# A change to a kernel

A Trainium2 kernel in raw Bass. Each change is traced through the code before it is run; then its result is given, and at the end why.

## The inputs

From the reference program:

~~~python
kernel_name = 'mk_flamingo_gated_d4_seqx_r8_97fbf6'
~~~

The reference program's inputs, by name, type and shape:

~~~text
x: float32 [2, 512, 128]
ctx_1024: float32 [2, 77, 128]
mask_1x1xSxS2_bk1: bool [1, 1, 512, 77]
mask_BxSx1_ik1: int32 [2, 512, 1]
g_xattn: float32 [4]
g_ffn: float32 [4]
L0_xattn_Wq: float32 [128, 128]
L0_xattn_Wk: float32 [128, 128]
L0_xattn_Wv: float32 [128, 128]
L0_xattn_Wp: float32 [128, 128]
L0_xattn_bp: float32 [128]
L0_xattn_lq1: float32 [4]
L0_xattn_lk1: float32 [4]
L0_xattn_lq2: float32 [4]
L0_xattn_lk2: float32 [4]
L0_xattn_subln_w: float32 [8]
L0_ffn_router_w: float32 [128, 8]
L0_ffn_w1: float32 [8, 128, 512]
L0_ffn_w2: float32 [8, 512, 128]
L1_xattn_Wq: float32 [128, 128]
L1_xattn_bq: float32 [128]
L1_xattn_Wk: float32 [128, 128]
L1_xattn_bk: float32 [128]
L1_xattn_Wv: float32 [128, 128]
L1_xattn_bv: float32 [128]
L1_xattn_Wo: float32 [128, 128]
L1_xattn_bo: float32 [128]
L1_ffn_W_r: float32 [128, 128]
L1_ffn_W_k: float32 [128, 128]
L1_ffn_W_v: float32 [128, 128]
L1_ffn_mu_r: float32 [128]
L1_ffn_mu_k: float32 [128]
L2_xattn_Wq: float32 [128, 128]
L2_xattn_bq: float32 [128]
L2_xattn_Wk: float32 [128, 128]
L2_xattn_bk: float32 [128]
L2_xattn_Wv: float32 [128, 128]
L2_xattn_bv: float32 [128]
L2_xattn_Wo: float32 [128, 128]
L2_xattn_bo: float32 [128]
L2_ffn_router_w: float32 [8, 128]
L2_ffn_router_bias: float32 [8]
L2_ffn_sw1: float32 [128, 256]
L2_ffn_sw3: float32 [128, 256]
L2_ffn_sw2: float32 [256, 128]
L2_ffn_ew1: float32 [8, 128, 128]
L2_ffn_ew2: float32 [8, 128, 128]
L3_xattn_Wq: float32 [128, 128]
L3_xattn_bq: float32 [128]
L3_xattn_Wk: float32 [128, 128]
L3_xattn_bk: float32 [128]
L3_xattn_Wv: float32 [128, 128]
L3_xattn_bv: float32 [128]
L3_xattn_Wo: float32 [128, 128]
L3_xattn_bo: float32 [128]
L3_ffn_mosa_router_w: float32 [128, 8]
L3_ffn_mosa_wqkv: float32 [128, 8, 192]
L3_ffn_mosa_wo: float32 [512, 128]
L3_ffn_dense_wqkv: float32 [128, 8, 192]
L3_ffn_dense_wo: float32 [512, 128]
~~~

## The kernel

This version passes the check below. Parts that the changes do not touch are left out, as marked.

~~~python
from contextlib import ExitStack
import numpy as np
import concourse.bass as bass
from concourse import mybir
F32 = mybir.dt.float32
I32 = mybir.dt.int32
U8 = mybir.dt.uint8
ALU = mybir.AluOpType
ACT = mybir.ActivationFunctionType
AX = mybir.AxisListType
D = 128
B = 2
T = 512
N = B * T
NT = N // 128
TB = T // 128
SK = 77
E = 8
CAP = N // E
F = 512
EPS = 1e-5
# ... lines 22 to 25 left out
        dict(layer=2, nsub=2, nh=8, qd=64, mrow=64, scale=8 ** -0.5),
        dict(layer=3, nsub=2, nh=4, qd=64, mrow=64, scale=128 ** -0.5)]
for _c in ATTN:
    _c["rows"] = _c["nh"] * SK
    _c["chunks"] = [(c, min(128, _c["rows"] - c)) for c in range(0, _c["rows"], 128)]
NHD = 8
HP = 64
ROT = 32
SEL = T // 8
def signals(c):
# ... lines 36 to 47 stand in the diff
    at, out = 0, {}
    for name, w in widths:
        out[name] = (at, at + w)
        at += w
    out["_"] = at
    return out
CONST = columns(("ident", 128), ("center", 128), ("tri", 128), ("ones", 128), ("mean", 1),
                ("head8", 16), ("head8mean", 16), ("block8", 128), ("firstw", 64), ("slot0", 64),
# ... lines 56 to 111 left out
def build(nc, A, out):
    with ExitStack() as ctx:
        sems = {}
        def S(name):
            if name not in sems:
                sems[name] = ctx.enter_context(nc.semaphore(name))
            return sems[name]
        def sb(name, shape, dt=F32):
            return ctx.enter_context(nc.sbuf_tensor(name, shape, dt))
        PS = ctx.enter_context(nc.psum_tensor("PS", [128, 8, 512], F32))
# ... lines 122 to 147 left out
        mask3f = sb("mask3", [128, N])
        mask3 = mask3f[:].bitcast(I32)
        def C(name, p=128):
            lo, hi = CONST[name]
            return cst[0:p, lo:hi]
# ... lines 153 to 155 left out
        def V(name, p=128, j=None):
            lo, hi = COLS[name]
            return cols[0:p, lo:hi] if j is None else cols[0:p, lo + j:lo + j + 1]
# ... lines 159 to 161 left out
        ident = C("ident")
        sq = sb("sq", [128, B, T])
        xc = sb("xc", [128, B, T])
        veps = sb("veps", [128, B, TB])
        rstd = sb("rstd", [128, B, TB])
        mhalf = sb("mhalf", [128, 64])
        hp = sb("hp", [128, B, T + 1])
        h = [hp[:, b, 1:T + 1] for b in range(B)]
        tg = sb("tg", [128, 8])
        small = sb("small", [128, 16])
# ... lines 172 to 185 stand in the diff
        G = OT[:].rearrange("p b z t -> p b (z t)")
        qf = OT[:, 0]
        den4 = sb("den4", [32, 4, T])
        den = den4[0:8]
        rec = sb("rec", [128, B, TB, 32])
        att = sb("att", [128, B, T])
        rms = sb("rms", [128, B, 64])
        rmsr = sb("rmsr", [128, B, TB, 16])
        yb = sb("yb", [128, B, T])
        keep = wmoe[:, E * F:E * F + 5 * T].rearrange("p (c t) -> p c t", c=5)
        mbias = sb("mbias", [128, TB, SK])
        sm = wmoe[:, 0:4 * 308].rearrange("p (n k) -> p n k", n=2)
        pool_iota = sb("pool_iota", [128, 1024])
# ... lines 199 to 202 left out
        eo = sb("eo", [128, 2, 128])
        destb = sq[:].rearrange("p b t -> p (b t)")
        gateb = xc[:].rearrange("p b t -> p (b t)")
        kf = sb("kf", [SK, B, 128])
# ... lines 207 to 213 stand in the diff
        GT = [[sq[:, 0, :], sq[:, 1, :], xc[:, 0, :], xc[:, 1, :]], [PT[:, q, :] for q in range(4)]]
        xg = att[:, 0, :]
        sqk = OT[0:64, 0]
        spv = OT[0:64, 1]
        spp = att[0:64, 1, :]
        spo = yb[0:64, 0, :]
        sdiff = yb[0:64, 1, :]
# ... lines 221 to 231 left out
        loads = [[("xT", x[:]), ("const", cst[:])],
# ... lines 233 to 235 left out
                 [("wa2", wa2[:]), ("minus1", keys[64:72, 0:half_]), ("maskr", maskr[:]), ("maskq", maskq[:]),
                  ("mask3", mask3)],
                 [("sw13", sw13[:]), ("sw2", sw2[:]), ("ew1", wlate[:, 0:1024]), ("ew2", wlate[:, 1024:2048])],
                 [("wa3", wa3[:]), ("minus2", keys[64:68, half_:half_ + 16 * SK])],
                 [("const3", cst3[:]), ("wd", wd[:]), ("wod", wod[:]), ("wom", wom[:])],
                 [("wm", wm[:])]]
        lot = {name: n for n, group in enumerate(loads) for name, _ in group}
        @block.sync
        def _(sp):
# ... lines 245 to 251 stand in the diff
                    elif len(shape) == 4:
                        src = src.rearrange("p (a b c) -> p a b c", a=shape[1], b=shape[2])
                    sp.dma_start(dst, src).then_inc(S(f"loaded_{n}"), 16)
            for b in range(B):
                sp.wait_ge(S("x_ready"), 2 * 8 + b + 1 - 2)
                sp.dma_start(out[:, b * T:(b + 1) * T], x[:, b * T:(b + 1) * T]).then_inc(S("stored"), 16)
            sp.wait_ge(S("stored"), 16 * B)
# ... lines 259 to 261 left out
        class Chain:
            def __init__(self, eng, name):
                self.eng, self.name, self.n = eng, name, 0
            def __call__(self, ins):
                self.n += 1
                ins.then_inc(S(self.name), 1)
# ... lines 268 to 270 left out
        def _(pe):
            def mm(o, l, r, start=True, stop=True):
                return nc.tensor.matmul(o, l, r, start=start, stop=stop, skip_group_check=True)
            def layernorm(i):
                for b in range(B):
# ... lines 276 to 279 left out
                    else:
                        pe.wait_ge(S("x_ready"), k - 2)
                    mm(PS[:, 2 * b, :], C("center"), xb[b]).then_inc(S("ln_centered"), 1)
# ... lines 283 to 288 left out
                for b in range(B):
                    k = 2 * i + b + 1
                    pe.wait_ge(S("ln_rstd"), k)
                    for t in range(TB):
                        last = nc.tensor.transpose(PS[:, 2 * b + 1, t * 128:(t + 1) * 128],
                                                   rstd[:, b, t:t + 1].to_broadcast([128, 128]), ident)
                    last.then_inc(S("ln_bcast"), 1)
            def attention(a, i, w, kbias):
                c = ATTN[a]
# ... lines 298 to 304 stand in the diff
                              ctxr[:, :, 0:SK])
                last.then_inc(s_("keys"), 1)
                for b in range(B):
                    if b == 1:
                        pe.wait_ge(s_("v_placed"), before(a, "v_placed") + 1)
                    for j, (c0, m) in enumerate(chunks):
# ... lines 311 to 314 left out
                    last.then_inc(s_("values"), 1)
                layernorm(i)
                pe.wait_ge(s_("k_placed"), before(a, "k_placed") + 1)
                for b in range(B):
                    pe.wait_ge(S("ln_h"), 2 * i + b + 1)
                    if a == 0:
                        mm(PS[:, 4 + b, :], w[:, 0, :], h[b]).then_inc(s_("query"), 1)
                    else:
                        if b == 1:
                            pe.wait_ge(s_("v_placed"), before(a, "v_placed") + 2)
                        for s in range(nsub):
                            mm(PS[0:qd, 4 + 2 * b + s, :], w[:, 0, s * qd:(s + 1) * qd], h[b]).then_inc(s_("query"), 1)
# ... lines 327 to 332 stand in the diff
                        pe.wait_ge(s_("k_built"), before(a, "k_built") + nsub * (b + 1))
                        pe.wait_ge(s_("q_placed"), before(a, "q_placed") + nsub * (b + 1))
                    for t in range(TB):
                        n = TB * u + t
# ... lines 337 to 355 stand in the diff
                    pe.wait_ge(s_("max_placed"), before(a, "max_placed") + u + 1)
                    def pv(j):
                        g = u * nc_ + j
                        m = chunks[j][1]
                        pe.wait_ge(s_("p_masked" if a == 1 else "probs"), before(a, "p_masked" if a == 1 else "probs") + g + 1)
                        if j == 0 and u > 0:
                            pe.wait_ge(s_("o_taken"), before(a, "o_taken") + u)
                        last = mm(PS[0:64 + nh, 6, :], VA[a][0:m, b, s % 2, j, :], PT[0:m, g % 4, :],
                                  start=(j == 0), stop=(j == nc_ - 1))
                        last.then_inc(s_("weighed"), 1)
                    for j, (c0, m) in enumerate(chunks):
# ... lines 367 to 412 stand in the diff
                for b in range(B):
                    pe.wait_ge(S("ln_h"), 2 + b + 1)
                    for t in range(TB):
                        n = b * TB + t
                        nc.tensor.transpose(PS[:, 4 + b, t * 128:(t + 1) * 128], h[b][:, t * 128:(t + 1) * 128], ident)
# ... lines 418 to 421 left out
                mm(PS[:, 7, 0:64], C("ones"), rt[:, 4, :], start=False).then_inc(S("moe_cum"), 1)
# ... lines 423 to 455 left out
                def combine(e):
                    pe.wait_ge(S("moe_eo"), e + 1)
                    pe.wait_ge(S("moe_GT"), e + 1)
                    for k in range(2):
                        last = mm(PS[:, 2 + k, :], eo[:, e % 2, :], G[:, e % 2, k * 512:(k + 1) * 512],
                                  start=(e == 0), stop=(e == E - 1))
                    last.then_inc(S("moe_combined"), 1)
# ... lines 463 to 470 left out
            def linear():
# ... lines 472 to 499 left out
                for b in range(B):
                    pe.wait_ge(S("lin_att"), b + 1)
                    mm(PS[:, 6 + b, :], wa1[:, 3, :], att[:, b, :]).then_inc(S("lin_proj"), 1)
            def rwkv():
                layernorm(3)
                arrived(pe, "wf1")
                for b in range(B):
                    pe.wait_ge(S("mix_in"), 2 * b + 1)
                    mm(PS[:, 4 + 2 * b, :], wf1[:, 0, :], xc[:, b, :]).then_inc(S("mix_up"), 1)
                    pe.wait_ge(S("mix_in"), 2 * b + 2)
                    mm(PS[:, 5 + 2 * b, :], wf1[:, 1, :], sq[:, b, :]).then_inc(S("mix_up"), 1)
                for b in range(B):
                    pe.wait_ge(S("mix_k2"), b + 1)
                    mm(PS[:, 2 * b, :], wf1[:, 2, :], att[:, b, :]).then_inc(S("mix_v"), 1)
            def experts():
# ... lines 515 to 523 left out
                def ups(n):
                    j, b = divmod(n, 2)
                    if n >= 2:
                        pe.wait_ge(S("ex_act"), n - 1)
                        pe.wait_ge(S("ex_prod"), n - 1)
                    if j < 2:
                        mm(PS[:, 2 + n % 2, :], sw13[:, 0, j * 128:(j + 1) * 128], h[b]).then_inc(S("ex_up"), 1)
                        mm(PS[:, 4 + n % 2, :], sw13[:, 1, j * 128:(j + 1) * 128], h[b]).then_inc(S("ex_up"), 1)
# ... lines 532 to 538 stand in the diff
                    pe.wait_ge(S("ex_prod"), n + 1)
                    w = sw2[:, j, :] if j < 2 else ew2[:, j - 2, :]
                    mm(PS[:, b, :], w, PTB[:, n % 4, :], start=(j == 0), stop=(j == 9)).then_inc(S("ex_down"), 1)
                ups(0)
                for n in range(1, 21):
# ... lines 544 to 553 left out
            def final_layer():
# ... lines 555 to 570 left out
                pe.wait_ge(S("pool_set"), POOL_SET["last"])
# ... lines 572 to 587 left out
                def maxima(u):
                    pe.wait_ge(S("d_max"), u + 1)
                    if u > 1:
                        pe.wait_ge(S("d_rec"), u - 1)
                    for t in range(TB):
                        last = nc.tensor.transpose(PS[0:1, 7, t * 128:(t + 1) * 128], mxd[:, u % 2, t:t + 1], ident)
                    last.then_inc(S("d_max_row"), 1)
                def dens(u):
                    pe.wait_ge(S("d_taken"), u + 1)
                    pe.wait_ge(S("d_max_placed"), min(u + 2, 16))
                    for t in range(TB):
                        last = mm(PS[:, 7, t:t + 1], denr[0:1, u % 2, t * 128:(t + 1) * 128], C("ones", 1)[:, 0:1])
                    last.then_inc(S("d_dens"), 1)
                def shifted(u, k):
# ... lines 602 to 730 left out
        def _(act):
            A_ = nc.scalar.activation
            def layernorm(i):
                for b in range(B):
                    act.wait_ge(S("ln_centered"), 2 * i + b + 1)
                    A_(sq[:, b, :], PS[:, 2 * b, :], ACT.Square).then_inc(S("ln_act"), 1)
                    nc.scalar.copy(xc[:, b, :], PS[:, 2 * b, :]).then_inc(S("ln_act"), 1)
            def attention(a, i, kbias, obias, kfunc, qbias):
                c = ATTN[a]
                nsub, nh, qd, mr = c["nsub"], c["nh"], c["qd"], c["mrow"]
                s_ = lambda n: S("at_" + n)
                act.wait_ge(s_("keys"), before(a, "keys") + 1)
                for s in range(nsub):
                    src = PS[0:qd, 4 + s // 2, (s % 2) * 154:(s % 2) * 154 + 154]
                    dst = kT[0:qd, s, :]
                    if a > 0:
                        last = A_(dst, src, kfunc, bias=V(kbias, qd, s))
                    else:
# ... lines 749 to 754 stand in the diff
                            act.wait_ge(s_("query"), before(a, "query") + b + 1)
                            nc.scalar.copy(QA[0:qd, b, s, :],
                                           PS[s * qd:(s + 1) * qd, 4 + b, :]).then_inc(s_("q_placed"), 1)
                        else:
                            act.wait_ge(s_("query"), before(a, "query") + nsub * b + s + 1)
                            A_(QA[0:qd, b, s, :], PS[0:qd, 4 + 2 * b + s, :], ACT.Identity,
# ... lines 761 to 769 stand in the diff
                        if g >= 4:
# ... lines 771 to 782 stand in the diff
                    act.wait_ge(S("moe_logits"), b + 1)
                    nc.scalar.copy(htok[:, b * TB:(b + 1) * TB, :],
                                   PS[:, 4 + b, :].rearrange("p (t f) -> p t f", t=TB)).then_inc(S("moe_htok"), 1)
                act.wait_ge(S("moe_diff"), 1)
                A_(rt[:, 2, :], rt[:, 1, :], ACT.Exp).then_inc(S("moe_exp"), 1)
                act.wait_ge(S("moe_slots"), 1)
                for k in range(2):
                    nc.scalar.copy(destb[:, k * 512:(k + 1) * 512], PS[:, 4 + k, :]).then_inc(S("moe_bcopied"), 1)
                act.wait_ge(S("moe_slots"), 2)
                for k in range(2):
                    nc.scalar.copy(gateb[:, k * 512:(k + 1) * 512], PS[:, 6 + k, :]).then_inc(S("moe_bcopied"), 1)
                for e in range(E):
# ... lines 795 to 797 left out
                    A_(hid[:, e % 2, :], PS[:, 4 + e % 2, :], ACT.Gelu_apprx_tanh).then_inc(S("moe_gelu"), 1)
            def linear():
                layernorm(2)
                for b in range(B):
                    act.wait_ge(S("lin_num"), b + 1)
                    nc.scalar.copy(yb[:, b, :], PS[:, 2 * b, :]).then_inc(S("lin_numc"), 1)
                for b in range(B):
                    act.wait_ge(S("lin_proj"), b + 1)
                    act.wait_ge(S("lin_att"), b + 1)
                    A_(yb[:, b, :], PS[:, 6 + b, :], ACT.Identity, bias=V("bo1")).then_inc(S("lin_y"), 1)
            def rwkv():
                layernorm(3)
                for b in range(B):
                    act.wait_ge(S("mix_up"), 2 * b + 1)
                    A_(yb[:, b, :], PS[:, 4 + 2 * b, :], ACT.Sigmoid).then_inc(S("mix_act"), 1)
                    act.wait_ge(S("mix_up"), 2 * b + 2)
                    A_(PTB[:, b, :], PS[:, 5 + 2 * b, :], ACT.Relu).then_inc(S("mix_act"), 1)
            def experts():
                layernorm(5)
                act.wait_ge(S("ex_logits"), 1)
                A_(rt[:, 0, :], PS[:, 6, 0:64], ACT.Sigmoid).then_inc(S("ex_sig"), 1)
                for n in range(20):
# ... lines 820 to 826 stand in the diff
                        act.wait_ge(S("ex_prod"), n - 3)
                    A_(PTB[:, 4 + n % 4, :], PS[:, 2 + n % 2, :],
                       ACT.Silu if n < 4 else ACT.Gelu).then_inc(S("ex_act"), 1)
            def final_layer():
                layernorm(7)
                act.wait_ge(S("sp_cleared"), 1)
                for b in range(B):
                    act.wait_ge(S("sp_router"), b + 1)
                    nc.scalar.copy(wk[32 * b:32 * b + 8, :], PS[0:8, 4 + b, :]).then_inc(S("sp_work"), 1)
# ... lines 836 to 853 left out
                for u in range(NU):
                    r, z = divmod(u, 2)
                    act.wait_ge(S("d_max_row"), u + 1)
                    nc.scalar.copy(QK[64:65, r % 2, z, :], PS[0:1, 7, :]).then_inc(S("d_max_placed"), 1)
                    for k in range(4):
# ... lines 859 to 862 left out
                        A_(PTB[:, g % 8, k * 128:512], PS[:, 4 + g % 2, k * 128:512], ACT.Exp,
                           scale=HP ** -0.5).then_inc(S("d_probs"), 1)
                        if k == 0 and z == 0 and r + 1 < NU // 2:
                            pair(r + 1)
                for b in range(B):
# ... lines 868 to 870 left out
                    nc.scalar.copy(xg, PS[:, 2, :]).then_inc(S("sp_x"), 1)
                    for q in range(4):
                        act.wait_ge(S("sp_turned"), 4 * b + q + 1)
                        nc.scalar.copy(GT[b][q], PS[:, 4 + q % 2, :]).then_inc(S("sp_GT"), 1)
# ... lines 875 to 877 left out
                    for j in range(2):
                        nc.scalar.copy(sqk[:, j, :], PS[64 * j:64 * j + 64, 0, :]).then_inc(S("sp_qk_placed"), 1)
# ... lines 880 to 882 left out
                    nc.scalar.copy(spv[:, 0, :], PS[0:64, 3, :]).then_inc(S("sp_v_placed"), 1)
                    if b:
                        act.wait_ge(S("sp_factor"), b)
                    A_(sps[:, 0, :], PS[0:64, 4, 0:8], ACT.Sigmoid).then_inc(S("sp_gate"), 1)
                    act.wait_ge(S("sp_diff"), b + 1)
                    A_(spp, sdiff, ACT.Exp, scale=HP ** -0.5).then_inc(S("sp_p"), 1)
                    act.wait_ge(S("sp_pT"), b + 1)
                    nc.scalar.copy(spv[:, 1, :], PS[0:64, 2, :]).then_inc(S("sp_pT_placed"), 1)
                    act.wait_ge(S("sp_o"), b + 1)
                    nc.scalar.copy(spo, PS[0:64, 3, :]).then_inc(S("sp_o_placed"), 1)
            arrived(act, "cols")
            A_(tg[:], V("g"), ACT.Tanh).then_inc(S("gates"), 1)
            act.wait_ge(S("lam_dots"), 2)
            A_(small[:, 2:4], small[:, 0:2], ACT.Exp).then_inc(S("gates"), 1)
# ... lines 897 to 905 left out
        def _(dve):
            link = Chain(dve, "dve_own")
            v = nc.vector
            def layernorm(i):
                for b in range(B):
                    dve.wait_ge(S("ln_var"), 2 * i + b + 1)
                    v.tensor_scalar(veps[:, b, :], PS[:, 2 * b + 1, 0:TB], EPS, None, ALU.add).then_inc(S("ln_veps"), 1)
                for b in range(B):
# ... lines 914 to 916 left out
                    v.tensor_tensor(h[b], xc[:, b, :], PS[:, 2 * b + 1, :], ALU.mult).then_inc(S("ln_h"), 1)
            def widen(dst, src, width):
                n = src.shape[2]
                return v.tensor_copy(dst.rearrange("p (t n w) -> p t n w", t=TB, n=n),
                                     src.unsqueeze(3).to_broadcast([128, TB, n, width]))
            def residual(b, gate):
                v.scalar_tensor_tensor(xb[b], yb[:, b, :], tg[:, gate:gate + 1], xb[b], ALU.mult,
                                       ALU.add).then_inc(S("x_ready"), 1)
            def attention(a, i, layer):
                c = ATTN[a]
                nsub, nh, qd = c["nsub"], c["nh"], c["qd"]
                chunks = c["chunks"]
# ... lines 929 to 931 left out
                for b in range(B):
                    dve.wait_ge(s_("values"), before(a, "values") + b + 1)
# ... lines 934 to 942 left out
                    last.then_inc(s_("v_placed"), 1)
                layernorm(i)
                units = [(b, s) for b in range(B) for s in range(nsub)]
                def maxima(u):
                    b, s = units[u]
                    for t in range(TB):
                        n = TB * u + t
                        dve.wait_ge(s_("scores"), before(a, "scores") + n + 1)
                        nb = c["rows"] // 308
                        src = PS[:, 2 * (n % 2):2 * (n % 2) + nb, 0:308].rearrange("p j (h k) -> p j h k", k=SK)
                        if a == 1:
                            dst = sm[:, n % 2, :].rearrange("p (j h k) -> p j h k", j=2, k=SK)
                            for j in range(2):
                                ins = v.tensor_tensor(dst[:, j], src[:, j],
                                                      mbias[:, t, :].unsqueeze(1).to_broadcast([128, 4, SK]), ALU.add)
                            link(ins)
                            src = dst
# ... lines 960 to 1009 stand in the diff
                link(v.tensor_tensor(v3(tmp), v3(vals), m.unsqueeze(2).to_broadcast([128, 8, 8]), ALU.is_equal))
                link(v.tensor_tensor(tmp, tmp, C("firstw"), ALU.mult))
                link(v.tensor_reduce(m, v3(tmp), AX.X, ALU.max))
                link(v.tensor_tensor(v3(out_), v3(tmp), m.unsqueeze(2).to_broadcast([128, 8, 8]), ALU.is_equal))
            v3 = lambda t: t.rearrange("p (t e) -> p t e", e=8)
            def moe():
# ... lines 1016 to 1023 left out
                for t in range(1, NT):
                    ins = v.tensor_tensor(rt[:, 4, t * 8:t * 8 + 8], rt[:, 4, t * 8 - 8:t * 8], rt[:, 3, t * 8 - 8:t * 8],
# ... lines 1026 to 1028 left out
                ins.then_inc(S("moe_prefix"), 1)
# ... lines 1030 to 1040 left out
                dve.wait_ge(S("pool_set"), POOL_SET["iota"])
# ... lines 1042 to 1061 left out
            def linear():
# ... lines 1063 to 1066 left out
                v.tensor_copy(vs[:], PS[0:SK, 4, 256:512].rearrange("p (b f) -> p b f", b=B)).then_inc(S("lin_kf"), 1)
# ... lines 1068 to 1071 left out
                v.tensor_tensor(ksh[:], PS[:, 5, 256:288].rearrange("p (b f) -> p b f", b=B),
                                C("head8").unsqueeze(1).to_broadcast([128, B, 16]), ALU.mult).then_inc(S("lin_kvm"), 1)
                for b in range(B):
                    dve.wait_ge(S("lin_q"), b + 1)
                    link(v.tensor_scalar(qf[:, b, :], PS[:, 6 + b, :], V("bq1"), 8 ** -0.5, ALU.add, ALU.mult))
                    v.tensor_scalar(qf[:, b, :], qf[:, b, :], 0.0, 1e-6, ALU.max, ALU.add).then_inc(S("lin_qf"), 1)
                for b in range(B):
# ... lines 1079 to 1081 left out
                    widen(xc[:, b, :], rmsr[:, b, :, :], 8).then_inc(S("lin_rec"), 1)
                for b in range(B):
                    dve.wait_ge(S("lin_bcast"), b + 1)
                    dve.wait_ge(S("lin_numc"), b + 1)
                    v.tensor_tensor(att[:, b, :], yb[:, b, :], PS[:, 2 * b + 1, :], ALU.mult).then_inc(S("lin_att"), 1)
# ... lines 1087 to 1089 left out
            def rwkv():
                layernorm(3)
                for b in range(B):
                    dve.wait_ge(S("ln_h"), 2 * 3 + b + 1)
                    for mu, dst in ((0, xc), (1, sq)):
                        link(v.tensor_scalar(dst[:, b, :], hp[:, b, 0:T], small[:, 6 + mu:7 + mu], None, ALU.mult))
                        v.scalar_tensor_tensor(dst[:, b, :], h[b], V("mur" if mu == 0 else "muk"), dst[:, b, :],
                                               ALU.mult, ALU.add).then_inc(S("mix_in"), 1)
# ... lines 1098 to 1137 left out
            def final_layer():
# ... lines 1139 to 1147 left out
                def maxima(u):
                    dve.wait_ge(S("d_scores"), u + 1)
                    link(v.tensor_tensor(PS[:, 0:4, 384:512], PS[:, 0:4, 384:512],
                                         C3("causal").unsqueeze(1).to_broadcast([128, 4, 128]), ALU.add))
                    for t in range(TB):
                        ins = v.tensor_reduce(mxd[:, u % 2, t:t + 1], PS[:, t, (3 - t) * 128:512], AX.X, ALU.max)
                    ins.then_inc(S("d_max"), 1)
# ... lines 1155 to 1202 left out
                for t in range(1, TB):
                    ins = v.tensor_tensor(selT[:, 1, t * 16:t * 16 + 16], selT[:, 1, t * 16 - 16:t * 16],
# ... lines 1205 to 1207 left out
                ins.then_inc(S("sp_prefix"), 1)
# ... lines 1209 to 1219 left out
                for b in range(B):
# ... lines 1221 to 1230 left out
                    v.tensor_tensor(sqk[0:32, :, :], sqk[0:32, :, :], trig[:, 2:4, :], ALU.add).then_inc(S("sp_roped"), 1)
# ... lines 1232 to 1246 left out
                    for z in range(2):
                        ins = v.tensor_tensor(
# ... lines 1249 to 1252 left out
                    ins.then_inc(S("sp_zs"), 1)
                    for q in range(4):
# ... lines 1255 to 1257 left out
                        widen(wide[:, n % 2, :], recd[:, b, :, 2 * q:2 * q + 2], 64).then_inc(S("d_wide"), 1)
# ... lines 1259 to 1262 left out
                    v.scalar_tensor_tensor(xb[b], PS[:, 6 + b, :], tg[:, 7:8], xb[b], ALU.mult,
                                           ALU.add).then_inc(S("x_ready"), 1)
            arrived(dve, "cols", "const")
            link(v.tensor_tensor(small[:, 8:12], V("lq1"), V("lk1"), ALU.mult))
            v.tensor_reduce(small[:, 0:1], small[:, 8:12], AX.X, ALU.add).then_inc(S("lam_dots"), 1)
            dve.wait_ge(S("lam_dots"), 1)
            link(v.tensor_tensor(small[:, 8:12], V("lq2"), V("lk2"), ALU.mult))
            v.tensor_reduce(small[:, 1:2], small[:, 8:12], AX.X, ALU.add).then_inc(S("lam_dots"), 1)
# ... lines 1271 to 1281 left out
            dve.wait_ge(S("pool_set"), POOL_SET["keep"])
            attention(1, 4, 2)
            experts()
            dve.wait_ge(S("pool_set"), POOL_SET["mask3"])
# ... lines 1286 to 1288 left out
        def _(pool):
            g = nc.gpsimd
            def layernorm(i):
                for b in range(B):
                    pool.wait_ge(S("ln_veps"), 2 * i + b + 1)
# ... lines 1294 to 1304 stand in the diff
                        g.tensor_tensor(KA[a][0:qd, b, s, :].rearrange("p (n k) -> p n k", k=SK),
                                        kT[0:qd, s, b * SK:(b + 1) * SK].unsqueeze(1).to_broadcast([qd, nh, SK]),
                                        km.unsqueeze(2).to_broadcast([qd, nh, SK]), ALU.mult).then_inc(s_("k_built"), 1)
                layernorm(i)
                if a == 0:
                    for b in range(B):
                        pool.wait_ge(s_("rms_eps"), before(a, "rms_eps") + b + 1)
                        g.tensor_tensor(rmsr[:, b, :, :], rms[:, b, :].rearrange("p (t n) -> p t n", t=TB),
                                        mhalf[:].rearrange("p (t n) -> p t n", t=TB), ALU.pow).then_inc(s_("rms_r"), 1)
            def final_layer():
                layernorm(7)
                g.memset(VD[:, :, :, 64:65], 1.0).then_inc(S("pool_set"), 1)
                pool.wait_ge(S("pool_set"), POOL_SET["last"] - 1)
                g.memset(QK[64:65, :, 2:4, :], -1.0).then_inc(S("pool_set"), 1)
                for r in range(B * NHD // 2):
                    pool.wait_ge(S("d_raw"), 4 * (r + 1))
                    g.tensor_tensor(QK[0:32, r % 2, :, :], QK[0:32, r % 2, :, :],
                                    C3("ropec", 0, 32).unsqueeze(1).to_broadcast([32, 4, T]),
                                    ALU.mult).then_inc(S("d_roped"), 1)
                    pool.wait_ge(S("d_roped"), 2 * r + 1)
# ... lines 1325 to 1333 stand in the diff
                    for z in range(2):
                        last = g.tensor_copy(VA[a][:, b, z, :, 64:64 + nh], C(one).rearrange("p (c n) -> p c n", n=nh))
                        last.then_inc(S("pool_set"), 1)
            attention(0, 0)
            g.iota(pool_iota[:], [[1, 1024]], base=0, channel_multiplier=0,
                   allow_small_or_imprecise_dtypes=True).then_inc(S("pool_set"), 1)
# ... lines 1340 to 1342 left out
            g.tensor_scalar(keep, maskr[:], -1.0, 1.0, ALU.mult, ALU.add).then_inc(S("pool_set"), 1)
            g.tensor_scalar(mbias[:], maskq[:], NEG, None, ALU.mult).then_inc(S("pool_set"), 1)
            g.tensor_copy(mask3f[:], mask3).then_inc(S("pool_set"), 1)
# ... lines 1346 to 1351 left out
def layout(i):
    f = np.float32
    A = {}
# ... lines 1355 to 1402 left out
    A["mask3"] = np.tile(i["mask_BxSx1_ik1"].reshape(1, N), (128, 1))
    A.update(constants())
    return {k_: np.ascontiguousarray(a) for k_, a in A.items()}
def kernel(**inputs):
# ... lines 1407 to 1410 left out
    A = {k: nc.dram_tensor(k + "_dram", a.shape, mybir.dt.from_np(a.dtype), kind="ExternalInput").ap()
# ... lines 1412 to 1417 left out
~~~

## The check

Each version is built for the chip and then run in the instruction-level simulator with its race detector on. The run must end, and the outputs must be finite and agree with the reference within bounds. A version can fail by a data race, a semaphore race, a deadlock, NaN or inf, wrong values, a read of memory that it has not written, or a refusal by the build. The simulator fills memory that was never written with NaN and refuses most reads of bytes that still belong to an earlier tile. The race detector takes semaphore waits and drains, with what follows from them, as order. Queue order serves between TensorE's matmuls and transposes, except in the row-tile case below; on another engine it does not order a compute instruction's write after an earlier compute instruction's read, whatever the distance. It also counts as data races, when nothing orders them, two engines on one PSUM bank and 32-partition quadrant, reads included; two matmuls from different row tiles of one tiling mode into one bank and quadrant; and two Pool instructions in which different Q7 cores both read or both write the same 16 partitions, the cores being counted from each operand's start partition. A wait on an engine's compute instruction covers its earlier compute instructions. Most reads of SBUF or PSUM bytes last written under another tensor's name are refused, padding included.

## Change 1, to the kernel above

~~~diff
--- before.py
+++ after.py
@@ -36,12 +36,12 @@
     units = B * c["nsub"]
     parts = units * len(c["chunks"])
     first = B if c["layer"] == 0 else 0
-    return dict(keys=1, k_placed=1, values=B, v_placed=B, query=B if c["layer"] == 0 else units, q_placed=units,
+    return dict(q_zeroed=1, keys=1, k_placed=1, values=B, v_placed=B, query=B if c["layer"] == 0 else units, q_placed=units,
                 k_built=units, scores=units * TB, max_taken=units * TB, max_rows=units, max_placed=units,
                 shifted=parts, probs=parts, weighed=parts, p_masked=parts if c["layer"] == 2 else 0, o_taken=units,
-                dens=B, recs=B, rec_bcast=B, att_raw=first, att_sq=first, rms_ms=first, rms_eps=first, rms_r=first,
+                dens=B, recs=B, rec_bcast=B * c["nsub"] // 2, normed=first, att_raw=first, att_sq=first, rms_ms=first, rms_eps=first, rms_r=first,
                 rms_wide=first, rms_bcast=first, att_done=B, projected=B, y_placed=B)
-POOL_SET = dict(ones=10, iota=11, keep=13, mask3=14, last=16)
+POOL_SET = dict(ones=11, iota=12, keep=14, mask3=15, last=17)
 def before(a, name):
     return sum(signals(c)[name] for c in ATTN[:a])
 def columns(*widths):
@@ -172,14 +172,14 @@
         kT = sb("kT", [64, 4, B * SK])
         keys = sb("keys", [128, 8 * 8 * SK])
         half_ = 4 * 8 * SK
-        KA = [keys[0:40, :].rearrange("p (b s k) -> p b s k", b=B, s=4),
-              keys[0:72, 0:half_].rearrange("p (b s k) -> p b s k", b=B, s=2),
-              keys[0:68, half_:half_ + 4 * 4 * SK].rearrange("p (b s k) -> p b s k", b=B, s=2)]
+        KA = [keys[:, :].rearrange("p (b s k) -> p b s k", b=B, s=4),
+              keys[:, 0:half_].rearrange("p (b s k) -> p b s k", b=B, s=2),
+              keys[:, half_:half_ + 4 * 4 * SK].rearrange("p (b s k) -> p b s k", b=B, s=2)]
         VD = keys[:, 0:B * TB * NHD * 65].rearrange("p (n h d) -> p n h d", n=NT, h=NHD)
         va8 = sb("va8", [128, B, 2, 5, 72])
         VA = [va8, va8, sb("va16", [128, B, 2, 3, 68])]
         PTB = sb("PTB", [128, 8, T])
-        QA = PTB[0:72].rearrange("p (b s) t -> p b s t", b=B)
+        QA = PTB[:].rearrange("p (b s) t -> p b s t", b=B)
         mx = sb("mx", [128, B, 4, TB, 8])
         PT = sb("PT", [128, 4, T])
         OT = sb("OT", [128, B, 2, T])
@@ -207,7 +207,7 @@
         vs = sb("vs", [SK, B, 128])
         kvm = sb("kvm", [128, B, 128])
         ksh = sb("ksh", [128, B, 16])
-        combT = pool_iota[0:8, :]
+        combT = pool_iota
         rt = sb("rt", [128, 10, 64])
         QK = wmoe[0:65, 0:8 * T].rearrange("p (r j t) -> p r j t", r=2, j=4)
         AVT = wmoe[:, 8 * T:16 * T].rearrange("p (b n t) -> p b n t", b=B, n=4)
@@ -245,7 +245,11 @@
             for n, group in enumerate(loads):
                 if n == lot["wm"]:
                     sp.wait_ge(S("x_ready"), 2 * 6)
+                if n == lot["minus1"]:
+                    sp.wait_ge(S("x_ready"), 2)
                 for name, dst in group:
+                    if name == "minus0":
+                        sp.wait_ge(S("pool_set"), 1)
                     shape, src = dst.shape, A[name]
                     if len(shape) == 3:
                         src = src.rearrange("p (a b) -> p a b", a=shape[1])
@@ -298,7 +302,6 @@
                 nsub, nh, qd, mr = c["nsub"], c["nh"], c["qd"], c["mrow"]
                 chunks = c["chunks"]
                 s_ = lambda n: S("at_" + n)
-                K = mr + nh
                 arrived(pe, *(["ctx", "wa0"] if a == 0 else [f"wa{c['layer']}"]))
                 for s in range(nsub):
                     last = mm(PS[0:qd, 4 + s // 2, (s % 2) * 154:(s % 2) * 154 + 154], w[:, 1, s * qd:(s + 1) * qd],
@@ -327,6 +330,7 @@
                 units = [(b, s) for b in range(B) for s in range(nsub)]
                 arrived(pe, f"minus{a}")
                 pe.wait_ge(S("pool_set"), POOL_SET["ones"])
+                pe.wait_ge(s_("q_zeroed"), before(a, "q_zeroed") + 1)
                 def scores(u):
                     b, s = units[u]
                     if s == 0:
@@ -337,19 +341,24 @@
                         if n >= 2:
                             pe.wait_ge(s_("max_taken"), before(a, "max_taken") + n - 1)
                         for j in range(c["rows"] // 308):
-                            last = mm(PS[:, 2 * (n % 2) + j, 0:308], QA[0:qd, b, s, t * 128:(t + 1) * 128],
-                                      KA[a][0:qd, b, s, j * 308:(j + 1) * 308])
+                            last = mm(PS[:, 2 * (n % 2) + j, 0:308], QA[:, b, s, t * 128:(t + 1) * 128],
+                                      KA[a][:, b, s, j * 308:(j + 1) * 308])
                         last.then_inc(s_("scores"), 1)
                 def maxima(u):
                     b, s = units[u]
                     pe.wait_ge(s_("max_taken"), before(a, "max_taken") + TB * (u + 1))
                     if u == 0:
                         pe.wait_ge(s_("q_placed"), before(a, "q_placed") + nsub * B)
-                    elif s == 0:
-                        pe.wait_ge(s_("att_done"), before(a, "att_done") + b)
+                    for name, n in cleared(u):
+                        pe.wait_ge(s_(name), before(a, name) + n)
                     for t in range(TB):
                         last = nc.tensor.transpose(PS[0:nh, 7, t * 128:(t + 1) * 128], mx[:, b, s, t, 0:nh], ident)
                     last.then_inc(s_("max_rows"), 1)
+                def cleared(u):
+                    if u in (0, 1) or u <= nsub:
+                        return []
+                    return {(0, 5): [("recs", 1)], (0, 6): [("rms_eps", 1)], (0, 7): [("y_placed", 1)],
+                            (1, 3): [("recs", 1)], (2, 3): [("recs", 1)]}[a, u]
                 def weigh(u):
                     b, s = units[u]
                     nc_ = len(chunks)
@@ -367,46 +376,78 @@
                         g = u * nc_ + j
                         if g >= 2:
                             pe.wait_ge(s_("probs"), before(a, "probs") + g - 1)
-                        mm(PS[0:m, 4 + g % 2, :], KA[a][0:K, b, s, c0:c0 + m],
-                           QA[0:K, b, s, :]).then_inc(s_("shifted"), 1)
+                        mm(PS[0:m, 4 + g % 2, :], KA[a][:, b, s, c0:c0 + m],
+                           QA[:, b, s, :]).then_inc(s_("shifted"), 1)
                         if j >= 1:
                             pv(j - 1)
+                        if j == 2 and u + 1 < len(units):
+                            maxima(u + 1)
+                        elif j >= 1:
+                            step()
                     pv(nc_ - 1)
-                def tail(b):
+                    if nc_ == 3:
+                        step()
+                def dens(b):
                     pe.wait_ge(s_("o_taken"), before(a, "o_taken") + nsub * (b + 1))
+                    pe.wait_ge(s_("max_placed"), before(a, "max_placed") + min(nsub * (b + 1) + 1, len(units)))
                     for t in range(TB):
                         for s in range(nsub):
                             at = t * 32 + s * nh
                             last = nc.tensor.transpose(PS[:, 7, at:at + nh], den[0:nh, s, t * 128:(t + 1) * 128],
                                                        ident[0:nh, 0:nh])
                     last.then_inc(s_("dens"), 1)
-                    pe.wait_ge(s_("recs"), before(a, "recs") + b + 1)
-                    for z in range(nsub // 2):
-                        for t in range(TB):
-                            last = nc.tensor.transpose(PS[:, 7 - z, t * 128:(t + 1) * 128],
-                                                       xc[:, z, t * 128:(t + 1) * 128], ident)
+                def spread(b, z):
+                    if z == 0:
+                        pe.wait_ge(s_("recs"), before(a, "recs") + b + 1)
+                    else:
+                        pe.wait_ge(s_("normed"), before(a, "normed") + b + 1)
+                    if z == 0:
+                        pe.wait_ge(s_("max_placed"), before(a, "max_placed") + placed(b))
+                    for t in range(TB):
+                        last = nc.tensor.transpose(PS[:, 7, t * 128:(t + 1) * 128],
+                                                   xc[:, z, t * 128:(t + 1) * 128], ident)
                     last.then_inc(s_("rec_bcast"), 1)
+                def placed(b):
+                    return min(unit[0] + 1, len(units))
+                def mean_squares(b):
+                    pe.wait_ge(s_("att_sq"), before(a, "att_sq") + b + 1)
+                    for t in range(TB):
+                        last = mm(PS[:, 7, t * 16:(t + 1) * 16], sq[:, b, t * 128:(t + 1) * 128], C("head8mean"))
+                    last.then_inc(s_("rms_ms"), 1)
+                def rms_spread(b):
+                    pe.wait_ge(s_("rms_wide"), before(a, "rms_wide") + b + 1)
+                    pe.wait_ge(s_("max_placed"), before(a, "max_placed") + placed(b))
+                    for t in range(TB):
+                        last = nc.tensor.transpose(PS[:, 7, t * 128:(t + 1) * 128],
+                                                   xc[:, 0, t * 128:(t + 1) * 128], ident)
+                    last.then_inc(s_("rms_bcast"), 1)
+                def project(b):
+                    pe.wait_ge(s_("att_done"), before(a, "att_done") + b + 1)
+                    mm(PS[:, 7, :], w[:, 3, :], att[:, b, :]).then_inc(s_("projected"), 1)
+                def ending(b):
+                    yield lambda: dens(b)
+                    yield lambda: spread(b, 0)
                     if a == 0:
-                        pe.wait_ge(s_("att_sq"), before(a, "att_sq") + b + 1)
-                        for t in range(TB):
-                            last = mm(PS[:, 6, t * 16:(t + 1) * 16], sq[:, b, t * 128:(t + 1) * 128], C("head8mean"))
-                        last.then_inc(s_("rms_ms"), 1)
-                        pe.wait_ge(s_("rms_wide"), before(a, "rms_wide") + b + 1)
-                        for t in range(TB):
-                            last = nc.tensor.transpose(PS[:, 7, t * 128:(t + 1) * 128],
-                                                       xc[:, 0, t * 128:(t + 1) * 128], ident)
-                        last.then_inc(s_("rms_bcast"), 1)
-                    pe.wait_ge(s_("att_done"), before(a, "att_done") + b + 1)
-                    mm(PS[:, 6, :], w[:, 3, :], att[:, b, :]).then_inc(s_("projected"), 1)
-                    pe.wait_ge(s_("y_placed"), before(a, "y_placed") + b + 1)
+                        yield lambda: spread(b, 1)
+                        yield lambda: mean_squares(b)
+                        yield lambda: rms_spread(b)
+                    yield lambda: project(b)
+                todo, unit = [], [0]
+                def step():
+                    if todo:
+                        todo.pop(0)()
                 scores(0)
+                maxima(0)
                 for u in range(len(units)):
                     if u + 1 < len(units):
                         scores(u + 1)
-                    maxima(u)
+                    unit[0] = u + 1
                     weigh(u)
                     if units[u][1] == nsub - 1:
-                        tail(units[u][0])
+                        todo += ending(units[u][0])
+                while todo:
+                    step()
+                pe.wait_ge(s_("y_placed"), before(a, "y_placed") + B)
             def moe():
                 layernorm(1)
                 arrived(pe, "rw0")
@@ -532,7 +573,7 @@
                     else:
                         e = j - 2
                         mm(PS[:, 2 + n % 2, :], ew1[:, e, :], h[b]).then_inc(S("ex_up"), 1)
-                        mm(PS[:, 4 + n % 2, :], C("ident", 8)[:, e:e + 1].to_broadcast([8, 128]),
+                        mm(PS[:, 4 + n % 2, :], ident[:, e:e + 1].to_broadcast([128, 128]),
                            combT[:, b * T:(b + 1) * T]).then_inc(S("ex_up"), 1)
                 def downs(n):
                     j, b = divmod(n, 2)
@@ -749,6 +790,7 @@
                         last = nc.scalar.copy(dst, src)
                 last.then_inc(s_("k_placed"), 1)
                 layernorm(i)
+                act.wait_ge(s_("q_zeroed"), before(a, "q_zeroed") + 1)
                 for b in range(B):
                     for s in range(nsub):
                         if a == 0:
@@ -761,9 +803,23 @@
                                bias=V(qbias, qd, s)).then_inc(s_("q_placed"), 1)
                 units = [(b, s) for b in range(B) for s in range(nsub)]
                 chunks = c["chunks"]
-                for u, (b, s) in enumerate(units):
+                def place(u):
+                    b, s = units[u]
                     act.wait_ge(s_("max_rows"), before(a, "max_rows") + u + 1)
                     nc.scalar.copy(QA[mr:mr + nh, b, s, :], PS[0:nh, 7, :]).then_inc(s_("max_placed"), 1)
+                def square(b):
+                    act.wait_ge(s_("att_raw"), before(a, "att_raw") + b + 1)
+                    A_(sq[:, b, :], att[:, b, :], ACT.Square).then_inc(s_("att_sq"), 1)
+                def project(b):
+                    act.wait_ge(s_("projected"), before(a, "projected") + b + 1)
+                    A_(yb[:, b, :], PS[:, 7, :], ACT.Identity, bias=V(obias)).then_inc(s_("y_placed"), 1)
+                todo = []
+                def step():
+                    if todo:
+                        todo.pop(0)()
+                nothing = lambda: None
+                place(0)
+                for u, (b, s) in enumerate(units):
                     for j, (c0, m) in enumerate(chunks):
                         g = u * len(chunks) + j
                         act.wait_ge(s_("shifted"), before(a, "shifted") + g + 1)
@@ -771,12 +827,19 @@
                             act.wait_ge(s_("weighed"), before(a, "weighed") + g - 3)
                         A_(PT[0:m, g % 4, :], PS[0:m, 4 + g % 2, :], ACT.Exp,
                            scale=c["scale"]).then_inc(s_("probs"), 1)
+                        if j == 2 and u + 1 < len(units):
+                            place(u + 1)
+                        elif j >= 1:
+                            step()
+                    if len(chunks) == 3:
+                        step()
                     if s == nsub - 1:
                         if a == 0:
-                            act.wait_ge(s_("att_raw"), before(a, "att_raw") + b + 1)
-                            A_(sq[:, b, :], att[:, b, :], ACT.Square).then_inc(s_("att_sq"), 1)
-                        act.wait_ge(s_("projected"), before(a, "projected") + b + 1)
-                        A_(yb[:, b, :], PS[:, 6, :], ACT.Identity, bias=V(obias)).then_inc(s_("y_placed"), 1)
+                            todo += [nothing, nothing, lambda b=b: square(b), nothing, nothing, lambda b=b: project(b)]
+                        else:
+                            todo += [nothing, nothing, lambda b=b: project(b)]
+                while todo:
+                    step()
             def moe():
                 layernorm(1)
                 for b in range(B):
@@ -820,7 +883,7 @@
                     if n == 4:
                         act.wait_ge(S("ex_combT"), 1)
                         for k in range(2):
-                            last = nc.scalar.copy(combT[:, k * 512:(k + 1) * 512], PS[0:8, 6 + k, :])
+                            last = nc.scalar.copy(combT[0:8, k * 512:(k + 1) * 512], PS[0:8, 6 + k, :])
                         last.then_inc(S("ex_combT_placed"), 1)
                     act.wait_ge(S("ex_up"), 2 * n + 1)
                     if n >= 4:
@@ -960,50 +1023,69 @@
                         v.tensor_reduce(mx[:, b, s, t, 0:nh].rearrange("p (j h) -> p j h", h=4), src, AX.X, ALU.max).then_inc(s_("max_taken"), 1)
                 def take(u):
                     b, s = units[u]
-                    if a == 1:
-                        for j, (c0, m) in enumerate(chunks):
+                    for j, (c0, m) in enumerate(chunks):
+                        if a == 1:
                             g = u * len(chunks) + j
                             dve.wait_ge(s_("probs"), before(a, "probs") + g + 1)
                             v.scalar_tensor_tensor(PT[0:m, g % 4, :], PT[0:m, g % 4, :], BIG, keep[0:m, j, :],
                                                    ALU.min, ALU.mult).then_inc(s_("p_masked"), 1)
+                        if j >= 1 and not (j == 2 and u + 1 < len(units)):
+                            step()
+                    if len(chunks) == 3:
+                        step()
                     dve.wait_ge(s_("weighed"), before(a, "weighed") + len(chunks) * (u + 1))
                     z = s % 2
                     v.tensor_copy(OT[64 * z:64 * z + 64, b, s // 2, :], PS[0:64, 6, :])
                     v.tensor_copy(den[0:nh, s, :], PS[64:64 + nh, 6, :]).then_inc(s_("o_taken"), 1)
-                def tail(b):
+                def reciprocals(b):
                     dve.wait_ge(s_("dens"), before(a, "dens") + b + 1)
                     link(v.reciprocal(rec[:, b, :, 0:nsub * nh],
                                       PS[:, 7, 0:128].rearrange("p (t n) -> p t n", t=TB)[:, :, 0:nsub * nh]))
                     for z in range(nsub // 2):
                         ins = widen(xc[:, z, :], rec[:, b, :, 2 * z * nh:2 * (z + 1) * nh], 64 // nh)
                     ins.then_inc(s_("recs"), 1)
-                    dve.wait_ge(s_("rec_bcast"), before(a, "rec_bcast") + b + 1)
+                def normalise(b):
+                    dve.wait_ge(s_("rec_bcast"), before(a, "rec_bcast") + nsub // 2 * b + 1)
                     if a == 0:
-                        link(v.tensor_tensor(OT[:, b, 0, :], OT[:, b, 0, :], PS[:, 7, :], ALU.mult))
-                        link(v.tensor_tensor(OT[:, b, 1, :], OT[:, b, 1, :], PS[:, 6, :], ALU.mult))
-                        ins = v.scalar_tensor_tensor(att[:, b, :], OT[:, b, 1, :], small[:, 4:5], OT[:, b, 0, :],
-                                                     ALU.mult, ALU.add)
-                        ins.then_inc(s_("att_raw"), 1)
-                        dve.wait_ge(s_("rms_ms"), before(a, "rms_ms") + b + 1)
-                        v.tensor_scalar(rms[:, b, :], PS[:, 6, 0:64], EPS, None, ALU.add).then_inc(s_("rms_eps"), 1)
-                        dve.wait_ge(s_("rms_r"), before(a, "rms_r") + b + 1)
-                        widen(xc[:, 0, :], rmsr[:, b, :, :], 8).then_inc(s_("rms_wide"), 1)
-                        dve.wait_ge(s_("rms_bcast"), before(a, "rms_bcast") + b + 1)
-                        v.scalar_tensor_tensor(att[:, b, :], att[:, b, :], small[:, 5:6], PS[:, 7, :], ALU.mult,
-                                               ALU.mult).then_inc(s_("att_done"), 1)
+                        v.tensor_tensor(OT[:, b, 0, :], OT[:, b, 0, :], PS[:, 7, :], ALU.mult).then_inc(s_("normed"), 1)
+                        dve.wait_ge(s_("normed"), before(a, "normed") + b + 1)
                     else:
                         v.tensor_tensor(att[:, b, :], OT[:, b, 0, :], PS[:, 7, :], ALU.mult).then_inc(s_("att_done"), 1)
+                def combine(b):
+                    dve.wait_ge(s_("rec_bcast"), before(a, "rec_bcast") + 2 * b + 2)
+                    link(v.tensor_tensor(OT[:, b, 1, :], OT[:, b, 1, :], PS[:, 7, :], ALU.mult))
+                    v.scalar_tensor_tensor(att[:, b, :], OT[:, b, 1, :], small[:, 4:5], OT[:, b, 0, :],
+                                           ALU.mult, ALU.add).then_inc(s_("att_raw"), 1)
+                def root(b):
+                    dve.wait_ge(s_("rms_ms"), before(a, "rms_ms") + b + 1)
+                    v.tensor_scalar(rms[:, b, :], PS[:, 7, 0:64], EPS, None, ALU.add).then_inc(s_("rms_eps"), 1)
+                    dve.wait_ge(s_("rms_r"), before(a, "rms_r") + b + 1)
+                    widen(xc[:, 0, :], rmsr[:, b, :, :], 8).then_inc(s_("rms_wide"), 1)
+                def scale(b):
+                    dve.wait_ge(s_("rms_bcast"), before(a, "rms_bcast") + b + 1)
+                    v.scalar_tensor_tensor(att[:, b, :], att[:, b, :], small[:, 5:6], PS[:, 7, :], ALU.mult,
+                                           ALU.mult).then_inc(s_("att_done"), 1)
+                def add(b):
                     dve.wait_ge(s_("y_placed"), before(a, "y_placed") + b + 1)
                     if a == 2:
                         link(v.tensor_tensor(yb[:, b, :], yb[:, b, :], mask3f[:, b * T:(b + 1) * T], ALU.mult))
                     residual(b, layer)
+                todo = []
+                def step():
+                    if todo:
+                        todo.pop(0)()
                 maxima(0)
-                for u in range(len(units)):
+                for u, (b, s) in enumerate(units):
                     if u + 1 < len(units):
                         maxima(u + 1)
                     take(u)
-                    if units[u][1] == nsub - 1:
-                        tail(units[u][0])
+                    if s == nsub - 1:
+                        if a == 0:
+                            todo += [lambda f=f, b=b: f(b) for f in (reciprocals, normalise, combine, root, scale, add)]
+                        else:
+                            todo += [lambda f=f, b=b: f(b) for f in (reciprocals, normalise, add)]
+                while todo:
+                    step()
             def first_max(vals, out_, tmp, m):
                 v3 = lambda t: t.rearrange("p (t e) -> p t e", e=8)
                 link(v.tensor_reduce(m, v3(vals), AX.X, ALU.max))
@@ -1294,11 +1376,13 @@
                     g.tensor_tensor(rstd[:, b, :], veps[:, b, :], mhalf[:, 0:TB], ALU.pow).then_inc(S("ln_rstd"), 1)
             def attention(a, i):
                 c = ATTN[a]
-                nsub, nh, qd = c["nsub"], c["nh"], c["qd"]
+                nsub, nh, qd, mr = c["nsub"], c["nh"], c["qd"], c["mrow"]
                 s_ = lambda n: S("at_" + n)
                 pool.wait_ge(s_("k_placed"), before(a, "k_placed") + 1)
                 if a == 1:
                     arrived(pool, "minus1")
+                g.memset(QA if a == 0 else QA[mr:128, :, 0:nsub], 0.0).then_inc(s_("q_zeroed"), 1)
+                pool.wait_ge(s_("q_zeroed"), before(a, "q_zeroed") + 1)
                 km = C({0: "kmask4", 1: "kmask8", 2: "kmask16"}[a], qd)
                 for b in range(B):
                     for s in range(nsub):
@@ -1325,9 +1409,10 @@
                     pool.wait_ge(S("d_swap"), 4 * (r + 1))
                     g.tensor_tensor(QK[0:32, r % 2, :, :], QK[0:32, r % 2, :, :], den4[:],
                                     ALU.add).then_inc(S("d_roped"), 1)
+            g.memset(keys[:, :], 0.0).then_inc(S("pool_set"), 1)
             g.memset(mhalf[:], -0.5).then_inc(S("pool_set"), 1)
             g.memset(hp[:, :, 0:1], 0.0).then_inc(S("pool_set"), 1)
-            pool.wait_ge(S("pool_set"), 2)
+            pool.wait_ge(S("pool_set"), 3)
             arrived(pool, "const")
             for a, one, nh in ((0, "vone8", 8), (2, "vone16", 4)):
                 for b in range(B):
~~~

### Trace

**Step 1, the hunks.**
- signals: `q_zeroed`, `normed` added; `rec_bcast` = B*nsub//2; POOL_SET up by 1.
- KA, QA widened to 128 partitions of `keys`, `PTB`.
- combT = all of `pool_iota`.
- Sync: `minus1` lot waits x_ready 2, minus0 waits pool_set 1.
- PE: waits q_zeroed; scores and shifted use K=128; maxima(u+1) moves into weigh(u); the tail becomes steps, all on bank 7.
- PE experts: gate broadcast with K=128.
- ACT: q_zeroed wait, place/square/project as steps; combT[0:8] copy.
- DVE: tail split into six or three steps.
- Pool: QA memset with q_zeroed; keys memset; wait 3.

**Step 2, Pool counts.** keys, mhalf, hp give 3; the VA copies add 2*2*2 = 8, so 11 = ones. iota 12, keep 13, mbias 14 (= "keep"), mask3 15, VD 16 = last-1, QK 17. These agree. Sync's wait for 1 is met by the keys memset, Pool's first increment; Pool waits on nothing before it. No cycle.

**Step 3, keys contents.** Are rows 72..127 written? `g.memset(keys[:, :], 0.0)` covers all 4928 columns, and PE waits pool_set 11. minus0 lands afterwards. minus1 (rows 64:72) would race with layer 0's K=128 reads, but Sync waits x_ready 2, after the last PE use. minus2 is in a later group of the same Sync stream. KA[1] and KA[2] rows 0:64 are rebuilt with qd=64, which replaces minus0's rows. Closed.

**Step 4, QA contents.** a=0: the memset covers everything; ACT waits q_zeroed, writes rows 0:32, and place writes from mr. a=1,2: rows 64:128 of slots s=0,1 are zeroed. Do scores(u) meet the maximum rows already filled? place(u) needs max_rows u+1, and maxima(u) waits max_taken 4(u+1), so scores(u) has ended. Does the a=1 memset overtake rwkv's PTB users? Pool waits k_placed, after ACT's own Relu writes, and keys comes after PE waited mix_k2. For a=2, PE waited ex_prod and read PTB in downs before keys. The DVE lines between are partly left out.

**Step 5, step counts.** a=0 and a=1 have 616 rows, 5 chunks: steps at j=1,3,4, maxima/place at j=2. a=2 has 308 rows, 3 chunks: steps at j=1 and at the end. PE, ACT and DVE pop equally often, with six entries each for a=0 and three otherwise.

**Step 6, bank 7, a=0.** Unit 4: dens(0), maxima(5), spread 0, spread 1. dens waits max_placed 5. maxima(5) waits recs 1, so DVE has read the sums. spread 0 waits max_placed min(5+1,8)=6, so place(5) has read. spread 1 waits normed 1. Unit 5: mean_squares waits att_sq 1, which follows att_raw; maxima(6) waits rms_eps 1; rms_spread waits max_placed 7; project waits att_done 1. Unit 6: maxima(7) waits y_placed 1. Each write follows the former read.

**Step 7, bank 7, a=1 and a=2.** a=1 unit 2: dens, maxima(3) after recs 1, spread after max_placed 4, project. dens(1) has no y_placed wait; does ACT's project(0) read race it? ACT's exps of unit 3 come later on ACT, and PE's pv waits on p_masked, which follows probs; that covers the earlier read. a=2: project(0) falls in unit 3 j=1, and the exp of j=2 follows, which pv(2) waits on. Last drains run in matching order.

**Step 8, deadlock.** PE unit 5 mean_squares needs ACT's square at unit 4 j=4, needing DVE combine at unit 4 j=4, needing spread 1 from PE unit 4 j=4. All earlier. pv(0) of unit 5 needs o_taken 5, at the end of take(4), which needs weighed 25. scores(6) needs maxima(6) on DVE, after take(4); PE is then past unit 4. No cycle.

**Step 9, reused SBUF.** take(4) writes `den` slot 0 while dens(0) reads it? reciprocals(0) waits dens 1 first. xc[:,0] is rewritten by rms_wide after rec_bcast 1, and by recs of b=1 after rms_bcast 1. rec_bcast reaches 4, with waits 2b+1 and 2b+2; a=1,2 use b+1. Consistent.

**Step 10, combT.** Rows 8..127 hold iota values, finite, multiplied by ident zeros; out = row e. PE is behind Pool's later ln_rstd. Slicing the tensor is legal.

**Step 11, Pool cores.** `g.memset(QA[mr:128, :, 0:nsub], 0.0)` starts at partition 64 for a=1. Counted from the operand's start, core 0 writes partitions 64..79, core 1 80..95. The preceding Pool writes, `g.tensor_scalar(keep, ...)`, mbias and `g.tensor_copy(mask3f[:], mask3)`, start at partition 0, so core 4 writes 64..79. Is anything ordering them before the memset? The waits between are k_placed and arrived minus1. k_placed hangs on ACT, then PE's keys, then PE's rwkv work; this reaches Pool only through ln_rstd of layer 3. keep overlays wmoe, holding experts' weights, so it has to follow layer 1; the layernorm calls therefore probably stand in left-out lines 1340 to 1342, ahead of mask3, though those and 1346 to 1351 are not printed. DVE waits "keep" only on its own queue, before its attention(1), and k_placed does not follow from that. minus1 is a DMA gated by x_ready 2, far earlier. The Trainium skill's GPSIMD engine reference states that nothing synchronises cores between consecutive Pool instructions. The check counts two cores writing the same 16 partitions as a race. The bytes differ, but the kernel puts `pool.wait_ge(S("pool_set"), POOL_SET["last"] - 1)` between the VD memset and the one at QK[64:65], which are also different bytes. The q_zeroed wait covers only what follows the memset.

**Step 12, the same place for a=2.** layernorm(5)'s rstd write is covered: PE waited ln_rstd before keys. For a=0 the memset starts at 0. Only a=1 is open.

**Step 13, weighing.** Counts, banks and data close. The one open place is the a=1 memset from partition 64 after the mask3 copy, unordered on every schedule if the left-out lines fall as inferred. The forecast is a data race between Pool cores, held with moderate confidence.

Verdict before the run: it fails with a data race (chance of passing: 45 in 100).

### Result

The version passed the check.

## Why change 1 passed

A near version failed with a data race:

~~~text
RaceCondition: Single-core race (core 0)
READ(keys) without proper synchronization with prior op WRITE(keys) that updates loaded_4 to 32, but this READ only waited on loaded_4 >= 0. The prior op is SDMA packets on HWDGE queue of SP (qSPDynamicHW) engines 0,1,2,3,4,5,6,7 (#13 on engine 0).
Prior Instruction I-66 :  SP DMACopy out=[dt.float32@keys_set+315392:[[4928, 8], [1, 2464]]] in=[dt.float32@minus1_dram_set:[[2464, 8], [1, 2464]]] queue=qSPDynamicHW mode=Copy oob_is_err=True cce_op=AluOpType.bypass single_packet=False ant_dge_precooked=True  update:S[loaded_4]+=16
[cut]
~~~

From that version to this one:

~~~diff
--- before.py
+++ after.py
@@ -42,5 +42,5 @@
                 dens=B, recs=B, rec_bcast=B * c["nsub"] // 2, normed=first, att_raw=first, att_sq=first, rms_ms=first, rms_eps=first, rms_r=first,
                 rms_wide=first, rms_bcast=first, att_done=B, projected=B, y_placed=B)
-POOL_SET = dict(ones=11, iota=12, keep=14, mask3=15, last=18)
+POOL_SET = dict(ones=11, iota=12, keep=14, mask3=15, last=17)
 def before(a, name):
     return sum(signals(c)[name] for c in ATTN[:a])
@@ -246,4 +246,6 @@
                 if n == lot["wm"]:
                     sp.wait_ge(S("x_ready"), 2 * 6)
+                if n == lot["minus1"]:
+                    sp.wait_ge(S("x_ready"), 2)
                 for name, dst in group:
                     if name == "minus0":
@@ -1381,4 +1383,5 @@
                     arrived(pool, "minus1")
                 g.memset(QA if a == 0 else QA[mr:128, :, 0:nsub], 0.0).then_inc(s_("q_zeroed"), 1)
+                pool.wait_ge(s_("q_zeroed"), before(a, "q_zeroed") + 1)
                 km = C({0: "kmask4", 1: "kmask8", 2: "kmask16"}[a], qd)
                 for b in range(B):
~~~

The easiest place to break was `KA`. The old kernel read `keys[0:40, :]` in layer 0, so the DMA of `minus1` into `keys[64:72, 0:half_]` touched other partitions and needed no wait. The change makes layer 0's matmuls read all 128 partitions, so that early DMA now writes bytes they read.

The near version's message shows this: a DMA into `keys+315392`, which is 64 × 4928 (row 64), over 8 rows and 2464 columns, and a READ that waited on `loaded_4 >= 0`. The 2464 columns are the four 616-column blocks of b=0. The reader is likely one of layer 0's matmuls; the message is cut before naming it.

This version adds `sp.wait_ge(S("x_ready"), 2)` before that lot. `x_ready` reaches 2 only after the second `residual`, behind `y_placed`, `projected` and every layer-0 score and shifted matmul. Later readers call `arrived(pe, f"minus{a}")`. The deciding rule is the checker's: a Sync DMA's write and a compute engine's read of the same bytes need semaphore order between them. The message reports the read running after the write without a wait on it; the repair orders the write after the layer-0 reads. The Trainium skill's DMA page gives the completion semaphore as the ordering for DMAs that depend on each other.

The near version also had `last=18` and no Pool wait on `q_zeroed`; neither difference was run alone.

On a chip. No chip run of this version is shown, and a pass in the simulator leaves that open.

The trace in hindsight. Step 11 went wrong. It took `g.memset(QA if a == 0 else QA[mr:128, :, 0:nsub], 0.0)` for a=1 as unordered after the copy of `mask3`. It rested on a guessed place for the layernorm calls and hardened into a forecast. The chain it traced covers the copy if the copy stands before Pool's `layernorm(3)`: `k_placed` follows PE's `keys`, PE's rwkv runs `layernorm(3)` before that, and PE waits on `ln_rstd`, which covers all earlier Pool work. Pool's rstd for layer 3 likely follows the `mask3` copy, which would cover it; the lines that would settle this are not printed. Step 12's "Only a=1 is open" and Step 13's forecast repeat the error.

The step did say that the `q_zeroed` wait covers what follows the memset, but it did not name the pair that this line guards. That memset starts at partition 64, so core 0 writes 64 to 79, while the next layernorm's `rstd` write starts at 0 and core 4 writes them. `pool.wait_ge(s_("q_zeroed"), before(a, "q_zeroed") + 1)` orders the two; its removal alone was not run.

Step 3 was right and named the near version's fault and its closing line. Step 5 missed that the last unit also steps at j=2; all three engines do so alike.

To carry over. When a matmul's operands are widened to more partitions, list every DMA and engine write into the added rows and find the wait that orders each one against the wider reads: ahead of them if it fills the rows for them, behind the last of them if it overwrites what they read. Before calling two Pool writes unordered, follow the waits back through the other engines to Pool's latest covered instruction.
